# A change to a kernel

A Trainium2 kernel in raw Bass. Each change is traced through the code before it is run; then its result is given, and at the end why.

## The inputs

From the reference program:

~~~python
kernel_name = 'mk_metaformer_d2_conv_nhwc768_r4_fcccb0'
~~~

The reference program's inputs, by name, type and shape:

~~~text
x: float32 [8, 16, 16, 192]
L0_conv_qkv_w: float32 [576, 192]
L0_conv_qkv_b: float32 [576]
L0_conv_proj_w: float32 [192, 192]
L0_conv_proj_b: float32 [192]
L0_conv_rel_pos_h: float32 [27, 16]
L0_conv_rel_pos_w: float32 [27, 16]
L0_ffn_Wg: float32 [192, 8]
L0_ffn_bg: float32 [8]
L0_ffn_W1: float32 [8, 192, 768]
L0_ffn_b1: float32 [8, 768]
L0_ffn_W2: float32 [8, 768, 192]
L0_ffn_b2: float32 [8, 192]
L1_conv_qkv_w: float32 [144, 48]
L1_conv_proj_w: float32 [192, 192]
L1_conv_proj_b: float32 [192]
L1_ffn_gate_w: float32 [8, 192]
L1_ffn_w1: float32 [8, 192, 768]
L1_ffn_b1: float32 [8, 768]
L1_ffn_w2: float32 [8, 768, 192]
L1_ffn_b2: float32 [8, 192]
~~~

## The kernel

This version passes the check below. Parts that the changes do not touch are left out, as marked.

~~~python
from contextlib import ExitStack
import concourse.bass as bass
from concourse import mybir
F32 = mybir.dt.float32
F32R = mybir.dt.float32r
BF16 = mybir.dt.bfloat16
F16 = mybir.dt.float16
I32 = mybir.dt.int32
ALU = mybir.AluOpType
ACT = mybir.ActivationFunctionType
AX = mybir.AxisListType
P = 128
IMGS, SIDE, C = 8, 16, 192
PIX = SIDE * SIDE
T = IMGS * PIX
# ... lines 16 to 18 left out
BT = T // BLKS
TPB = BT // P
NEG = -float(2 ** 30)
WS, NH, HD = 14, 12, 16
WA = WS * WS
WAH = WA // 2
# ... lines 25 to 27 left out
NB = 2 * NB1
# ... lines 29 to 43 left out
GRP, GCH = 4, C // 4
SPU = 8
E, F, FT = 8, 768, 768 // P
SLOTS = 42
MT = (2 * T - E) // P + E
KA, KB = P, C - P
W1C, W2C = 2 * F, FT * C
LN_EPS = (1e-6, 1e-5, 1e-6, 1e-5)
def build(nc, a, out):
    ctx = ExitStack()
    with ctx:
# ... lines 55 to 63 left out
        yd = [dram(f"yd{l}", [2 * T, C]) for l in range(2)]
        qkvd = dram("qkvd", [HD, 3 * len(DIL) * SPU, GRP, PIX])
        y1d = dram("y1d", [GRP * len(DIL) * SPU, PIX, HD])
        x_sb = sb("x_sb", [P, TILES, C])
        xnT = sb("xnT", [P, 4096])
        xnT_v = xnT[0:KC, :].rearrange("p (k t) -> p k t", k=2)
        xn = sb("xn", [P, 2, TPB, C])
        cst = sb("cst", [P, a["cst"].shape[1]])
        wv0 = sb("wv0", [KC, 2, C])
        wp = [sb(f"wp{l}", [KC + 1, 2, C]) for l in range(2)]
        bv0 = sb("bv0", [P, C])
# ... lines 75 to 77 left out
        b1s = [sb(f"b1s{l}", [P, E * FT]) for l in range(2)]
# ... lines 79 to 96 left out
        te = sb("te", [1, SLOTS], I32)
# ... lines 98 to 102 left out
        ps = ctx.enter_context(nc.psum_tensor("ps", [P, 8, 512], F32))
        at = 0
        CST, CST_AT = {}, {}
        for name, n in (("ident", 128), ("rev", E), ("lt", E * E), ("tok", TILES), ("iots", SLOTS), ("ones", 1), ("power", 1),
# ... lines 107 to 109 left out
        ident = CST["ident"]
# ... lines 111 to 122 left out
        def xt_(word, shape, parts=P):
            n = 1
            for s in shape:
                n *= s
            v = xnT[0:parts, word:word + n]
            names = "abcd"[:len(shape)]
            if len(shape) > 1:
                v = v.rearrange(f"p ({' '.join(names)}) -> p {' '.join(names)}",
                                **{k: s for k, s in zip(names, shape)})
            return v
        src_hi = ar(0, [3, BT]).bitcast(F32R)
        src_lo = ar(3 * BT, [3, BT]).bitcast(F32R)
        rel_hi = ar(6 * BT, [3, BT]).bitcast(F32R)
        rel_lo = ar(9 * BT, [3, BT]).bitcast(F32R)
        src_w = ar(12 * BT, [3, BT])
        rel_w = ar(15 * BT, [3, BT])
        pa = [ar(9216 + 1144 * i, [2, 2 * WA]) for i in range(EXPS)]
        pb = [ar(9216 + 1144 * i + 784, [3, NB]) for i in range(EXPS)]
        v0 = [ar(16080 + 1020 * i, [5, NH, VW]) for i in range(2)]
        relt = [ar(18120 + 1568 * i, [WS, H0 * WS]) for i in range(2)]
        ck, cq, cpt = ar(9216, [BT]), ar(9728, [BT]), ar(10240, [PADS])
        kq, kx = ar(10480, [NH]), ar(10492, [NH])
        vpad = rt[:, 2048:2048 + NH * VW].rearrange("p (h n) -> p h n", h=NH)
        o_tok = rt[:, 1232:2000].rearrange("p (t h c) -> p t h c", t=TPB, c=HD)
        osb = rt[:, 2252:2252 + BT]
        xnTb = [xt_(1024 * i, [2, BT], KC) for i in range(2)]
        qf = xt_(2048, [2, BT])
        ot = xt_(3072, [2, BT], KC + 1)
        wqk0 = rt[0:KC, 0:6 * P].rearrange("p (k m n) -> p k m n", k=2, m=3)
        mxa = rt[:, 768:792].rearrange("p (u q j) -> p u q j", u=2, q=4)
        mxb = rt[:, 792:798].rearrange("p (u j) -> p u j", u=2)
        rc = rt[:, 800:816].rearrange("p (t h) -> p t h", t=TPB)
        w1a = ar(0, [E, F])
        w1b = ar(E * F, [E, F // 2])
        w2s = ar(E * W1C, [E, FT, C])
        xn2 = w2s[:, E - 2:E].rearrange("p e f c -> p (e f c)")[:, 0:2 * TPB * C]\
            .rearrange("p (u t c) -> p u t c", u=2, t=TPB)
# ... lines 160 to 166 stand in the diff
        yt = ar(0, [TILES, 2, C])
        q0 = qq[:, :].rearrange("p (c h n) -> p c h n", c=CPB, h=HC)
        k0 = kk[:, :].rearrange("p (c h n) -> p c h n", c=CPB, h=HC)
        S = {}
        def s_(name):
            if name not in S:
                S[name] = sem(name)
            return S[name]
        def blocks_of(v):
            return v.rearrange("p (b i y x) -> p b i y x", b=BLKS, i=2, y=SIDE)
        block = ctx.enter_context(nc.Block())
        def normed(n, b):
            return xn[:, b % 2] if b < 2 or n % 2 == 0 else xn2[:, b % 2]
        first, rest = range(1), range(1, BLKS)
        TURNS = [(0, first), (0, rest), (1, range(BLKS - 1)), (1, range(BLKS - 1, BLKS))]
        TURNS += [(2, range(b, b + 1)) for b in range(BLKS)]
        TURNS += [(3, range(b, b + 1)) for b in range(BLKS)]
        def turn_of(n, bs):
            return TURNS.index((n, bs)) + 1
        def ln_moments(v, n, bs):
            turn = turn_of(n, bs)
            for b in bs:
                if n == 0:
                    v.wait_ge(s_(f"x_in{b}"), 16)
                for j in range(TPB):
                    last = nc.vector.bn_stats(stats[:, b, j, :], x_sb[:, b * TPB + j, :])
            last.then_inc(s_("ln_stats"), 1)
            v.wait_ge(s_("ln_stats"), turn)
            for b in bs:
                for j in range(TPB):
# ... lines 197 to 199 left out
            nc.vector.tensor_scalar(veps[:, bs[0]:bs[-1] + 1], mv[:, bs[0]:bs[-1] + 1, :, 1], LN_EPS[n], None, ALU.add)\
# ... lines 201 to 206 left out
        def ln_refine(v, n, bs):
# ... lines 208 to 214 left out
            nc.vector.scalar_tensor_tensor(r, w, 1.5, r, ALU.add, ALU.mult).then_inc(s_("ln_rstd"), 1)
# ... lines 216 to 237 left out
        def ln_transpose(pe, b):
# ... lines 239 to 241 left out
            for k in range(2):
                for j in range(TPB):
                    last = nc.tensor.transpose(ps[0:KC, b % 2 * 2 + k, j * P:(j + 1) * P],
                                               xn[:, b % 2, j, k * KC:(k + 1) * KC], ident)
# ... lines 246 to 255 left out
        def nx_transpose(pe, l, b):
# ... lines 257 to 263 left out
            for k in range(2):
                for j in range(TPB):
                    last = nc.tensor.transpose(ps[0:KC, nx_bank(l, b) + k, j * P:(j + 1) * P],
                                               normed(1, b)[:, j, k * KC:(k + 1) * KC], ident)
            last.then_inc(s_("nx_transposed"), 1)
        def nx_copy(act, l, b):
# ... lines 270 to 275 left out
            for half in range(2):
                cols = slice(half * BT // 2, (half + 1) * BT // 2)
# ... lines 278 to 359 left out
        def stores(kind):
            lo, hi = slice(0, H0), slice(H0, NH)
            q_hi, q_lo = slice(0, HD), slice(QLO, QLO + HD)
            k_hi, k_lo = slice(0, HD), slice(HD, 2 * HD)
            rh, rw = slice(QREL, QREL + WS), slice(QREL + WS, QREL + 2 * WS)
            lh, lw = slice(QRELLO, QRELLO + WS), slice(QRELLO + WS, QRELLO + 2 * WS)
# ... lines 366 to 378 left out
        def store(eng, kind, b):
            for to, rows, heads, src, m, p0, p1 in stores(kind):
                eng.dma_start(to[b, rows, heads].rearrange("r h n -> h r n"), src[p0:p1, m].bitcast(F32))\
                    .then_inc(s_(f"{STORED[kind]}{b}"), 16)
        def first_matrices(sp, l, lo, hi):
            for e in range(lo, hi):
                sp.dma_start(w1a[:, e], a[f"w1a_{l}"][e]).then_inc(s_("w_in"), 16)
                sp.dma_start(w1b[:, e], a[f"w1b_{l}"][e]).then_inc(s_("w_in"), 16)
        def attn0_sync(sp):
            def load(b, cc):
# ... lines 389 to 396 left out
                hs = slice(cc * HC, (cc + 1) * HC)
# ... lines 398 to 428 left out
        def attn0_pool(pool):
            def heads_split(kind, b):
                m = int(kind[1])
                pool.wait_ge(s_(EMPTIED[kind, b][0]), EMPTIED[kind, b][1])
                if m < 2:
                    rows = P if m == 0 else P // 2
                    for o, s in zip(natural_pieces(qf[0:rows, m]), window_pieces(src_w[0:rows, m])):
# ... lines 436 to 442 left out
            def rel_split(kind, b):
                m = int(kind[1])
                rows = H0 * WS if m < 2 else P - HD // 2
                pool.wait_ge(s_(EMPTIED[kind, b][0]), EMPTIED[kind, b][1])
                nc.gpsimd.tensor_copy(rel_hi[0:rows, m], rel_w[0:rows, m]).then_inc(s_("rel_rounded"), 1)
                pool.wait_ge(s_("rel_rounded"), b * 3 + {"r0": 1, "r1": 2, "r2": 3}[kind])
                nc.gpsimd.tensor_tensor(rel_lo[0:rows, m], rel_w[0:rows, m], rel_hi[0:rows, m].bitcast(F32),
# ... lines 450 to 456 left out
            ln_power(pool, 0, first)
# ... lines 458 to 482 left out
        def attn0_vector(v):
# ... lines 484 to 497 left out
            def values(b, g):
                v.wait_ge(s_("misc_full"), FULL[f"v{g}", b])
                bank, hs = BANK[f"v{g}", b], slice(g * HG, (g + 1) * HG)
                bias = bv0[:].rearrange("p (h c) -> p h c", c=HD)[:, hs]
                nc.vector.tensor_tensor(v0[b % 2][0:WAH, 0:4, hs, 0:HD],
                                        ps[0:WAH, bank, 0:4 * KC].rearrange("p (k h c) -> p k h c", k=4, c=HD),
                                        bias[0:WAH].unsqueeze(1).broadcast_to([WAH, 4, HG, HD]), ALU.add)
                nc.vector.tensor_tensor(v0[b % 2][0:NB, 4, hs, 0:HD],
                                        ps[0:NB, bank, 4 * KC:5 * KC].rearrange("p (h c) -> p h c", c=HD),
                                        bias[0:NB], ALU.add).then_inc(s_("dve_emptied"), 1)
# ... lines 508 to 519 left out
            def residual(b, half):
                v.wait_ge(s_("misc_full"), FULL[f"p{half}", b])
                xs = x_sb[:, b * TPB + 2 * half:b * TPB + 2 * half + 2, :]
                nc.vector.tensor_tensor(xs, xs, ps[:, BANK[f"p{half}", b], 0:2 * C].rearrange("p (t c) -> p t c", t=2), ALU.add)\
# ... lines 524 to 574 left out
        def attn0_tensor(pe):
            mm = nc.tensor.matmul
# ... lines 577 to 579 left out
            def transposes(b, k):
# ... lines 581 to 583 left out
                for j in range(TPB):
                    last = nc.tensor.transpose(ps[0:KC, BANK[f"x{k}", b], j * P:(j + 1) * P],
                                               xn[:, b % 2, j, k * KC:(k + 1) * KC], ident)
                last.then_inc(s_("misc_full"), 1)
            def queries_and_keys(b, m):
                pe.wait_ge(s_(EMPTIED["x1", b][0]), EMPTIED["x1", b][1])
                bank_free(pe, f"t{m}", b)
                for k in range(2):
                    last = mm(ps[:, BANK[f"t{m}", b], :], wqk0[:, k, m, :], xnTb[b % 2][:, k, :],
# ... lines 593 to 595 left out
            def relative(b, m, piece):
# ... lines 597 to 600 left out
                for at in PIECES[piece]:
                    for w in range(2):
                        if m < 2 and w != m:
                            continue
                        rows, r0 = (P, 0) if m < 2 else (P // 2, w * (P // 2))
                        cols = H0 * WS if m < 2 else P // 2 if w == 0 else P // 2 - HD // 2
                        q = qf[0:rows, m // 2].rearrange("p (i y x) -> p i y x", i=2, y=SIDE)
# ... lines 608 to 612 left out
                        last = mm(o, relt[w][0:rows, at, 0:cols], q, start=True, stop=True)
                if piece == 3:
                    last.then_inc(s_("misc_full"), 1)
            def values(b, g):
                bank_free(pe, f"v{g}", b)
                for k in range(5):
                    rows = NB if k == 4 else WAH
                    for kc in range(2):
                        last = mm(ps[0:rows, BANK[f"v{g}", b], k * KC:(k + 1) * KC],
                                  xnTb[b % 2][:, kc, k * WAH:k * WAH + rows],
                                  wv0[:, kc, g * KC:(g + 1) * KC], start=kc == 0, stop=kc == 1)
                last.then_inc(s_("misc_full"), 1)
            def scores_for_max(H, u):
# ... lines 626 to 632 left out
                if u < 2:
                    for c in range(2):
                        at = u * WA + c * WAH
                        last = mm(ps[0:WAH, SM + u, c * WA:(c + 1) * WA], q[:, at:at + WAH], k[:, u * WA:(u + 1) * WA],
                                  start=True, stop=True)
                else:
                    mm(ps[0:NB, SM + u, 0:NB], q[:, 2 * WA:BT], k[:, 2 * WA:BT], start=True, stop=True)
                    last = mm(ps[0:NB, SM + u, NB:NB + PADS], q[:, 2 * WA:BT], p_, start=True, stop=True)
                last.then_inc(s_("sm_done"), 1)
            def scores(H, u):
# ... lines 643 to 650 left out
                if u < 2:
                    for c in range(2):
                        at = u * WA + c * WAH
                        last = mm(ps[0:WAH, bank, c * WA:(c + 1) * WA], k[:, at:at + WAH], q[:, u * WA:(u + 1) * WA],
                                  start=True, stop=True)
                else:
                    rhs = q[:, 2 * WA:BT]
                    mm(ps[0:NB, bank, 0:NB], k[:, 2 * WA:BT], rhs, start=True, stop=True)
                    for c in range(2):
                        last = mm(ps[0:NB, bank, (c + 1) * NB:(c + 2) * NB], p_[:, c * NB:(c + 1) * NB], rhs,
                                  start=True, stop=True)
                last.then_inc(s_("st_done"), 1)
            def values_product(n, part):
# ... lines 664 to 670 left out
                for i in range(2 if part == 0 else 0):
                    for kc in range(2):
                        for j in range(HP):
                            mm(out_rows(j)[:, i * WA:(i + 1) * WA], v_[0:WAH, 2 * i + kc, g * HP + j],
                               pa[(n * HP + j) % EXPS][0:WAH, i, kc * WA:(kc + 1) * WA],
                               start=(i, kc) == (0, 0), stop=False, skip_group_check=True)
                for c in range(3 if part else 0):
                    for j in range(HP):
                        vs = v_[0:NB, 4, g * HP + j] if c == 0 else vpad[0:NB, g * HP + j]
                        last = mm(out_rows(j)[:, 2 * WA:BT], vs, pb[(n * HP + j) % EXPS][0:NB, c],
                                  start=False, stop=c == 2, skip_group_check=True)
                if part:
                    last.then_inc(s_("pv_done"), 1)
            def token_major(b, g):
                bank_free(pe, f"w{g}", b)
                pe.wait_ge(s_("os_ready"), b * (NH // HP) + g + 1)
                for t in range(TPB):
                    last = nc.tensor.transpose(ps[:, BANK[f"w{g}", b], t * P:t * P + OROWS], osb[0:OROWS, t * P:(t + 1) * P],
                                               ident[0:OROWS, 0:OROWS])
                last.then_inc(s_("misc_full"), 1)
            def transposed_maxima(G):
                bank_free(pe, "m", G)
                pe.wait_ge(s_("max_done"), (G + 1) * HC * UNITS)
                for k in range(4):
                    nc.tensor.transpose(ps[0:HC, BANK["m", G], k * WAH:(k + 1) * WAH], mxa[0:WAH, G % 2, k, :],
                                        ident[0:WAH, 0:WAH])
                nc.tensor.transpose(ps[0:HC, BANK["m", G], 2 * WA:BT], mxb[0:NB, G % 2, :], ident[0:NB, 0:NB])\
                    .then_inc(s_("misc_full"), 1)
            def transposed_outputs(b, g):
                bank_free(pe, f"o{g}", b)
                pe.wait_ge(s_(EMPTIED[f"w{g + 1}", b][0]), EMPTIED[f"w{g + 1}", b][1])
                for t in range(TPB):
                    last = nc.tensor.transpose(ps[0:KC, BANK[f"o{g}", b], t * P:(t + 1) * P],
                                               o_tok[:, t, g * HG:(g + 1) * HG].rearrange("p h c -> p (h c)"), ident)
                last.then_inc(s_("misc_full"), 1)
            def projection(b, half):
                pe.wait_ge(s_(EMPTIED["o1", b][0]), EMPTIED["o1", b][1])
                bank_free(pe, f"p{half}", b)
                for u in range(2):
                    at = (2 * half + u) * P
                    for k in range(2):
                        last = mm(ps[:, BANK[f"p{half}", b], u * C:(u + 1) * C], ot[0:KC + 1 - k, k, at:at + P], wp[0][0:KC + 1 - k, k, :],
# ... lines 713 to 715 left out
            def keep_clock(bank, n):
                for _ in range(n):
                    mm(ps[:, bank, :], filler[:, 0:P], filler, start=True, stop=True)
# ... lines 719 to 851 left out
            mm(ps[:, PV, :], ident, cst[:, 0:BT], start=True, stop=True)
            router_logits(pe, 0, 2)
        def attn0_scalar(act):
# ... lines 855 to 877 left out
            def copy_relative(b, m):
                rows = H0 * WS if m < 2 else P - HD // 2
# ... lines 880 to 882 left out
                for o, s in zip(window_pieces(rel_w[0:rows, m]), natural_pieces(ps[0:rows, BANK[f"r{m}", b], :])):
# ... lines 884 to 929 left out
                        round_heads(b + 2, 0)
                    if s == 7:
                        round_heads(b + 2, 2)
                    if s == 11:
                        copy_relative(b + 2, 1)
            def slot_b(b, s):
                if b and s == 1:
                    copy_outputs(b - 1, 0)
                if b + 2 < BLKS and s == 8:
                    copy_relative(b + 2, 0)
            def slot_c(b, s):
                n = (b * STEPS + s) // HP - 1
                if n >= 0 and s % HP == 1:
                    copy_products(n)
                if b and s == 3:
                    copy_outputs(b - 1, 1)
            for b in range(BLKS):
                for s in range(STEPS):
                    H = b * NH + s
                    exponentials(H, 0)
                    if H:
                        slot_c(b if s else b - 1, s - 1 if s else STEPS - 1)
                    exponentials(H, 1)
                    slot_a(b, s)
                    exponentials(H, 2)
                    slot_b(b, s)
            copy_outputs(BLKS - 1, 0)
            copy_products(GROUPS - 1)
            nx_copy(act, 0, 0)
            copy_outputs(BLKS - 1, 1)
# ... lines 960 to 978 stand in the diff
        hc = xnT[:, 3072:3072 + (P * PIECE + SLOTS * PIECE + COLS) // 2]
        hc16 = hc.bitcast(F16)
        rows16 = hc16[:, 0:P * PIECE].rearrange("p (n c) -> p n c", c=PIECE)
        slots16 = hc16[:, P * PIECE:(P + SLOTS) * PIECE].rearrange("p (s c) -> p s c", c=PIECE)
        tok16 = hc16[:, (P + SLOTS) * PIECE:(P + SLOTS) * PIECE + COLS].rearrange("p (q c) -> p q c", c=PIECE)
        def moe_sync(sp, l):
            if l == 0:
                sp.wait_ge(s_("pv_done"), GROUPS)
            else:
                sp.wait_ge(s_("y1_out"), 16 * 4 * len(DIL))
                sp.dma_start(hc, a["hc"]).then_inc(s_("hc_in"), 16)
                first_matrices(sp, l, 0, E)
            for e in range(E - 2):
                sp.dma_start(w2s[:, e], a[f"w2_{l}"][e]).then_inc(s_("w_in"), 16)
            if l == 0:
                sp.wait_ge(s_("misc_full"), FULL["p1", BLKS - 1])
                sp.dma_start(hc, a["hc"]).then_inc(s_("hc_in"), 16)
            for u in range(2):
                sp.wait_ge(s_(f"xn_kept{u}"), 16 * 4 * (l + 1))
            sp.wait_ge(s_("nx_transposed"), (l + 1) * BLKS)
            for e in range(E - 2, E):
                sp.dma_start(w2s[:, e], a[f"w2_{l}"][e]).then_inc(s_("w_in"), 16)
            sp.dma_start(b2s.rearrange("p e c -> p (e c)"), a[f"b2_{l}"]).then_inc(s_("w_in"), 16)
            for r in range(3):
                sp.wait_ge(s_(f"scattered{r}"), 16 * TRIPS * (l + 1))
            for b in range(BLKS):
                sp.dma_start(yt[:, b * TPB:(b + 1) * TPB],
                             yd[l].rearrange("(t p k) c -> p t k c", p=P, k=2)[:, b * TPB:(b + 1) * TPB])\
                    .then_inc(s_(f"y_in{b}"), 16)
        def moe_vector(v, l):
# ... lines 1009 to 1045 left out
            step(vec.tensor_tensor(logits, ps[:, LOGITS, 0:TILES * E].rearrange("p (t e) -> p t e", e=E),
                                   bg[l][:].unsqueeze(1).broadcast_to([P, TILES, E]), ALU.add))
            for k, (src, value) in enumerate(((logits, top), (masked, second))):
# ... lines 1049 to 1053 left out
                if k == 0:
                    vec.tensor_tensor(shifted, logits, per_token(top), ALU.subtract).then_inc(s_("shifted"), 1)
                    step(vec.scalar_tensor_tensor(masked, hot[:, 0], -1e30, logits, ALU.mult, ALU.add))
# ... lines 1057 to 1060 left out
            step(vec.tensor_scalar(counts.bitcast(I32), ps[:, RANKS, COLS * E:COLS * E + E], float(P - 1), None, ALU.add))
# ... lines 1062 to 1065 left out
            step(vec.tensor_reduce(first_tile, below, AX.X, ALU.add))
            vec.tensor_tensor(end, first_tile, tiles, ALU.add)
            step(vec.tensor_scalar(base, first_tile, float(P), None, ALU.mult))
            step(vec.tensor_tensor(slot, ps[:, RANKS, 0:COLS * E].rearrange("p (c e) -> p c e", e=E), per_column(base),
                                   ALU.add))
            step(vec.tensor_tensor(slot, slot, hot_flat, ALU.mult))
            step(vec.tensor_reduce(pos, slot, AX.X, ALU.add))
# ... lines 1073 to 1083 left out
            vec.tensor_tensor(ids, slots16.unsqueeze(1).broadcast_to([P, PIECES1, SLOTS, PIECE]),
                              slab16.unsqueeze(2).broadcast_to([P, PIECES1, SLOTS, PIECE]), ALU.is_equal)\
                .then_inc(s_("tilehot"), 1)
            rows_hot(0)
            v.wait_ge(s_("tilehot"), l + 1)
            vec.tensor_tensor(ids, ids, tok16.unsqueeze(2).broadcast_to([P, PIECES1, SLOTS, PIECE]), ALU.mult)\
                .then_inc(s_("hots_ready"), 1)
            for i in range(1, COLS // PIECE):
                rows_hot(i).then_inc(s_("hots_ready"), 1)
            step(vec.tensor_tensor(over, CST["iots"][0:1].unsqueeze(2).broadcast_to([1, SLOTS, E - 1]),
                                   end[0:1, 0:E - 1].unsqueeze(1).broadcast_to([1, SLOTS, E - 1]), ALU.is_ge))
            v.wait_ge(s_("tables_mm"), l + 1)
            step(vec.tensor_copy(low, ps[:, TABLES, SLOTS:2 * SLOTS]))
            step(vec.tensor_tensor(table, ps[:, TABLES, 0:SLOTS], low, ALU.add))
            vec.tensor_scalar(gidx[:], table, -1.0, 0.0, ALU.add, ALU.max).then_inc(s_("routed"), 1)
            step(vec.tensor_reduce(owner, over, AX.X, ALU.add))
            vec.tensor_copy(te[:], owner).then_inc(s_("te_ready"), 1)
            step(vec.tensor_scalar(low, low, 0.0, None, ALU.is_gt))
            vec.tensor_scalar(empty, table, 0.0, 4.0 * T, ALU.is_equal, ALU.mult)
            step(vec.scalar_tensor_tensor(twice, table, 2.0, low, ALU.mult, ALU.add))
            step(vec.scalar_tensor_tensor(sidx[:], twice, -2.0, empty, ALU.add, ALU.add))
            v.wait_ge(s_("exp_gates"), l + 1)
            step(vec.tensor_reduce(total, ex, AX.X, ALU.add))
            step(vec.reciprocal(gw[:, 0], total))
            step(vec.tensor_tensor(place, ex, hot[:, 1], ALU.mult))
            step(vec.tensor_reduce(share, place, AX.X, ALU.add))
            step(vec.tensor_tensor(gw[:, 1], share, gw[:, 0], ALU.mult))
            if l == 1:
                step(vec.tensor_tensor(total, gw[:, 0], gw[:, 1], ALU.add))
                step(vec.tensor_scalar(total, total, 1e-9, None, ALU.add))
                step(vec.reciprocal(total, total))
# ... lines 1115 to 1150 stand in the diff
                v.wait_ge(s_(f"y_in{b}"), 16 * (l + 1))
                for k in range(2):
                    if k:
                        v.wait_ge(s_("first_added"), l * BLKS + b + 1)
                    for t in range(b * TPB, (b + 1) * TPB):
                        last = vec.scalar_tensor_tensor(x_sb[:, t], yt[:, t, k], gw[:, k, t:t + 1], x_sb[:, t],
                                                        ALU.mult, ALU.add)
                    last.then_inc(s_("combined" if k else "first_added"), 1)
                if l == 0:
                    v.wait_ge(s_("combined"), b + 1)
                    ln_moments(v, 2, range(b, b + 1))
                    if b:
                        block_scales(v, 2, b - 1)
            if l == 0:
                block_scales(v, 2, BLKS - 1)
        def moe_tensor(pe, l):
            n0 = l * MT
            mm = nc.tensor.matmul
            if l == 0:
                nx_transpose(pe, l, BLKS - 1)
                router_logits(pe, l, BLKS - 1)
            else:
                nx_transpose(pe, l, 0)
                for b in range(BLKS):
                    if b + 1 < BLKS:
                        nx_transpose(pe, l, b + 1)
                    mm(ps[:, 5, 0:BT // 2], ident, cst[:, 0:BT // 2], start=True, stop=True)
                    router_logits(pe, l, b)
            pe.wait_ge(s_("hot_ready"), l + 1)
            flat = hotb_v.rearrange("p c e -> p (c e)")
            for h in range(2):
                last = mm(ps[:, TOTALS, h:h + 1], flat[:, h * P:(h + 1) * P], onesb[:, 0:1], start=True, stop=True)
            last.then_inc(s_("totals_mm"), 1)
            mm(ps[:, RANKS, 0:COLS * E], trib, flat, start=True, stop=False, skip_group_check=True)
            pe.wait_ge(s_("totals_out"), l + 1)
            for h in range(2):
                last = mm(ps[:, RANKS, 0:COLS * E + E], totb[:, h], maskb[:, h], start=False, stop=h == 1,
                          skip_group_check=True)
            last.then_inc(s_("ranks_mm"), 1)
            for _ in range(6):
                mm(ps[:, 0, :], ident, cst[:, 0:BT], start=True, stop=True)
            for c in range(COLS):
                if c % PIECE == 0:
                    pe.wait_ge(s_("hots_ready"), (l * COLS + c) // PIECE + 1)
                k = c // TILES
                last = mm(ps[:, TABLES, k * SLOTS:(k + 1) * SLOTS], rowhot[:, c // PIECE, :, c % PIECE],
                          ids[:, c // PIECE, :, c % PIECE],
                          start=c % TILES == 0, stop=c % TILES == TILES - 1)
            last.then_inc(s_("tables_mm"), 1)
            for _ in range(4):
# ... lines 1201 to 1238 stand in the diff
            act.wait_ge(s_("shifted"), l + 1)
            nc.scalar.activation(rt[:, 4 * TILES * E:5 * TILES * E], rt[:, 2 * TILES * E:3 * TILES * E], ACT.Exp)\
                .then_inc(s_("exp_gates"), 1)
# ... lines 1242 to 1249 stand in the diff
                for f in range(FT):
# ... lines 1251 to 1258 stand in the diff
            def held(kind, before):
                pool.wait_ge(s_(f"held{kind}"), before)
                nc.gpsimd.tensor_tensor(credit[0:1, 12 + kind:13 + kind], credit[0:1, 0:1], credit[0:1, 0:1], ALU.add)\
                    .then_inc(s_(f"held{kind}"), 1)
            def gather(n, r):
                nc.gpsimd.tensor_copy(gcur[:, r:r + 1], gidx[:, bass.ds(n - n0, 1)]).then_inc(s_("gcur_ready"), 1)
                pool.wait_ge(s_("gcur_ready"), n + 1)
                held(1, n)
                nc.gpsimd.indirect_dma_start(out=xg[r], out_offset=None, in_=xnd[l],
                                             in_offset=bass.IndirectOffsetOnAxis(ap=gcur[:, r:r + 1], axis=0))\
                    .then_inc(s_(f"gathered{r}"), 16)
            def scatter(n, r):
                pool.wait_ge(s_("y_ready"), n + 1)
                held(2, n)
                nc.gpsimd.tensor_copy(scur[:, r:r + 1], sidx[:, bass.ds(n - n0, 1)]).then_inc(s_("scur_ready"), 1)
                pool.wait_ge(s_("scur_ready"), n + 1)
                held(3, n)
                nc.gpsimd.indirect_dma_start(out=yd[l], out_offset=bass.IndirectOffsetOnAxis(ap=scur[:, r:r + 1], axis=0),
                                             in_=ys[r], in_offset=None, bounds_check=2 * T - 1, oob_is_err=False)\
                    .then_inc(s_(f"scattered{r}"), 16)
            n0 = l * MT
            for b in range(BLKS):
                if l == 0 and b in (0, BLKS - 1):
                    ln_power(pool, 1, range(BLKS - 1) if b == 0 else range(b, BLKS))
                if l == 1 and b == 0:
                    for turn in range(BLKS):
                        ln_power(pool, 3, range(turn, turn + 1))
                pool.wait_ge(s_("nx_ready"), l * BLKS + b + 1)
                rows = xnd[l][b * BT:(b + 1) * BT].rearrange("(t p) c -> p t c", p=P)
                for cols, src in ((slice(0, C), slice(0, C)), (slice(C, 2 * P), slice(KA, C))):
                    pool.dma_start(rows[:, :, cols], normed(1, b)[:, :, src]).then_inc(s_(f"xn_kept{b % 2}"), 16)
            for u in range(2):
                pool.wait_ge(s_(f"xn_kept{u}"), 16 * 4 * (l + 1))
# ... lines 1292 to 1307 stand in the diff
        NEIGH = [(dy, dx) for dx in (0, -1, 1) for dy in (-1, 0, 1)]
        NN = len(NEIGH)
        LAST_FIRST = range(len(DIL) - 1, -1, -1)
        TERMS = 6
        def position(i):
            return len(DIL) - 1 - i
        def halo(d):
            return QR + 2 * d
        def columns(d, dx):
            return max(0, -dx * d), SIDE - d * abs(dx)
        k1, v1, k_edges = [], [], []
        at1 = 0
        for d in DIL:
            n = HD * halo(d) * SIDE
            for views, home in ((k1, kk), (v1, qq)):
                rows_ = home[:, at1:at1 + n].rearrange("p (c y x) -> p c y x", c=HD, x=SIDE)
                views.append(rows_.bitcast(F32))
                k_edges += [rows_[0:32, :, 0:d, :], rows_[96:P, :, QR + d:QR + 2 * d, :]]
            at1 += n
        q_home = [pk[:, :, :].rearrange("p h n -> p (h n)").bitcast(F32)[:, k * HD * QPIX:(k + 1) * HD * QPIX] for k in range(2)]
        q_home.append(xn[:, :, :, :].rearrange("p u t c -> p (u t c)")[:, 0:HD * QPIX])
        q1 = [home.rearrange("p (c y x) -> p c y x", c=HD, x=SIDE) for home in q_home]
        stage = ar(0, [QKV_UNITS, GRP * PIX], KC)
        prod = ar(QKV_UNITS * GRP * PIX, [NN, HD, QPIX])
        term = [ar(k * HD * QPIX, [HD, QPIX]) for k in range(TERMS)]
        second_term = ar(TERMS * HD * QPIX, [HD, QPIX])
        acc = [ar((TERMS + 1 + i) * HD * QPIX, [QPIX * HD]) for i in range(3)]
        yl = xt_(0, [TILES, C])
        sc = [rt[:, i * NN * QPIX:(i + 1) * NN * QPIX] for i in range(3)]
        mx1 = rt[:, 3 * NN * QPIX:3 * NN * QPIX + QPIX]
# ... lines 1338 to 1346 left out
        def store_qkv(eng, phase):
            for k in range(STORES):
                unit, n = STORES * phase + k, ((2 - phase) * STORES + k) * UNIT
                eng.wait_ge(s_("qkv_staged"), 2 * unit + 2)
                eng.dma_start(qkvd[:, n:n + UNIT].rearrange("c n g x -> c n (g x)"), stage[:, unit])\
                    .then_inc(s_(f"qkv_out{phase}"), 16)
        def load_qkv(eng, i, t):
# ... lines 1354 to 1357 left out
            for quarter in range(4):
# ... lines 1359 to 1362 left out
                eng.dma_start(to.rearrange("p c y x -> p c (y x)"), src[:, :, lo * SIDE:hi * SIDE])\
# ... lines 1364 to 1375 left out
        def attn1_sync(sp):
# ... lines 1377 to 1392 left out
            flat = y1d.rearrange("s n c -> (s n c)").rearrange("(t p c) -> p t c", p=P, c=C)
# ... lines 1394 to 1404 left out
        def attn1_vector(v):
# ... lines 1406 to 1433 left out
            def weights(i):
                pos = position(i)
                v.wait_ge(s_("ex_ready"), pos + 1)
                vec.tensor_reduce(sm1[i], sc[i].rearrange("p (n x) -> p x n", n=NN), AX.X, ALU.add).then_inc(s_("norm"), 1)
# ... lines 1438 to 1455 left out
            def values(i):
# ... lines 1457 to 1463 left out
                for col in range(3):
# ... lines 1465 to 1472 left out
                    vec.tensor_tensor(in_columns(a_, i, 3 * col), in_columns(a_, i, 3 * col), in_columns(second_term, i, 3 * col),
                                      ALU.add).then_inc(s_("pv_term"), 1)
# ... lines 1475 to 1491 left out
            for b in range(BLKS):
# ... lines 1493 to 1495 left out
                nc.vector.tensor_tensor(xs, xs, ps[:, u:u + 2, 0:2 * C].rearrange("p h (t c) -> p h t c", t=2), ALU.add)\
# ... lines 1497 to 1502 left out
        def attn1_tensor(pe):
            mm = nc.tensor.matmul
            for b in range(BLKS):
                ln_transpose(pe, b)
            for t in range(2 * QKV_UNITS):
# ... lines 1508 to 1513 left out
                for g in range(2):
                    at = (2 * pair + g) * BT + image * PIX
                    last = mm(ps[0:KC, 4 + pair, g * PIX:(g + 1) * PIX], wqkv1[:, u % 3, :], xnT_v[:, u // 3, at:at + PIX],
                              start=True, stop=True)
                last.then_inc(s_("qkv_mm"), 1)
            def channel_sums(i):
# ... lines 1520 to 1522 left out
                for col in range(3):
                    pe.wait_ge(s_("qk_prod"), 3 * pos + col + 1)
                    to = ps[:, SCORES[pos][col // 2], col % 2 * 3 * QPIX:(col % 2 + 1) * 3 * QPIX]
                    for c in range(HD):
                        last = mm(to.rearrange("p (n x) -> p n x", n=3), ident, prod[:, 3 * col:3 * col + 3, c, :],
# ... lines 1528 to 1530 left out
            def neighbour_sums(i):
                pos = position(i)
                terms = [n // 3 for n in range(NN)] if pos == 0 else [n // 2 for n in range(6)]
                for k, col in enumerate(terms):
# ... lines 1535 to 1538 left out
                    for half in range(2):
                        cs = slice(half * HD // 2, (half + 1) * HD // 2)
                        src = term[m % TERMS][:, cs].rearrange("p c (y x) -> p (c y) x", x=SIDE)[:, :, x0:x0 + w]
                        dst = ps[:, SUMS[pos] + half, :].rearrange("p (r x) -> p r x", x=SIDE)[:, :, x0:x0 + w]
                        last = mm(dst, ident, src, start=k == 0, stop=k == len(terms) - 1, skip_group_check=True)
# ... lines 1544 to 1550 left out
            def transpose(b):
                pe.wait_ge(s_(f"yl_in{b}"), 16)
                if b >= 2:
                    pe.wait_ge(s_("yT_ready"), b - 1)
                for k in range(2):
                    for j in range(TPB):
                        last = nc.tensor.transpose(ps[0:KC, 4 + b % 2 * 2 + k, j * P:(j + 1) * P],
                                                   yl[:, b * TPB + j, k * KC:(k + 1) * KC], ident)
                last.then_inc(s_("yl_mm"), 1)
            def project(b):
# ... lines 1561 to 1566 left out
                for j in range(TPB):
                    for k in range(2):
                        last = nc.tensor.matmul(ps[:, b % 2 * 2 + j // 2, j % 2 * C:(j % 2 + 1) * C],
# ... lines 1570 to 1572 left out
            for _ in range(12):
                nc.tensor.matmul(ps[:, 4, :], ident, cst[:, 0:BT], start=True, stop=True)
# ... lines 1575 to 1579 left out
        def attn1_scalar(act):
# ... lines 1581 to 1589 left out
            def copy_scores(i):
                pos = position(i)
                for bank, cols, count in ((SCORES[pos][0], slice(0, 6 * QPIX), 2), (SCORES[pos][1], slice(6 * QPIX, NN * QPIX), 3)):
# ... lines 1593 to 1664 left out
        def _(v):
            nc.vector.memset(rt[:, 2304:2304 + BT], 1.0).then_inc(s_("filler_ready"), 1)
            ln_moments(v, 0, first)
            ln_refine(v, 0, first)
# ... lines 1669 to 1685 left out
            nc.vector.tensor_tensor(pk[0:R_MAX + 1], cpt[0:R_MAX + 1].unsqueeze(1).broadcast_to([R_MAX + 1, NH, PADS]),
                                    kx[0:R_MAX + 1].unsqueeze(2).broadcast_to([R_MAX + 1, NH, PADS]), ALU.add)\
# ... lines 1688 to 1725 left out
def layout(i):
# ... lines 1727 to 1729 left out
    o = {"x": i["x"].reshape(T, C)[tok]}
    def halves(w):
        return np.ascontiguousarray(w.reshape(2, KC, -1).transpose(1, 0, 2))
    def rows(b):
        return np.ascontiguousarray(np.broadcast_to(b.reshape(1, -1), (P, b.size)))
    w, b = i["L0_conv_qkv_w"], i["L0_conv_qkv_b"]
    cols = np.r_[0:H0 * HD, H0 * HD:C, C + H0 * HD:2 * C, C:C + H0 * HD]
# ... lines 1737 to 1739 left out
    for r in (R_HI, R_DUP, R_LO):
        kb[r:r + HD] = b[C:2 * C].reshape(NH, HD).T
    o["kb0"] = kb
    o["wv0"], o["bv0"] = halves(w[2 * C:].T), rows(b[2 * C:])
# ... lines 1744 to 1750 left out
    o["wp0"], o["bp0"] = halves(i["L0_conv_proj_w"].T), i["L0_conv_proj_b"].reshape(1, C)
    o["wp1"], o["bp1"] = halves(i["L1_conv_proj_w"].T), i["L1_conv_proj_b"].reshape(1, C)
# ... lines 1753 to 1756 left out
    o["wg0"], o["bg0"] = halves(i["L0_ffn_Wg"]), rows(i["L0_ffn_bg"])
    o["wg1"], o["bg1"] = halves(i["L1_ffn_gate_w"].T), np.zeros((P, E), f)
    for l, n in enumerate((("L0_ffn_W1", "L0_ffn_b1", "L0_ffn_W2", "L0_ffn_b2"),
                           ("L1_ffn_w1", "L1_ffn_b1", "L1_ffn_w2", "L1_ffn_b2"))):
        o[f"w1a_{l}"] = i[n[0]][:, :KA]
        w = i[n[0]][:, KA:].reshape(E, KB, FT // 2, 2, P).transpose(0, 3, 1, 2, 4)
        o[f"w1b_{l}"] = w.reshape(E, P, F // 2)
        o[f"b1_{l}"] = i[n[1]].reshape(E, FT, P).transpose(2, 0, 1).reshape(P, E * FT)
        o[f"w2_{l}"] = np.ascontiguousarray(i[n[2]].reshape(E, FT, P, C).transpose(0, 2, 1, 3))
        o[f"b2_{l}"] = rows(i[n[3]])
# ... lines 1767 to 1778 left out
    py, px = np.divmod(np.arange(WA), WS)
# ... lines 1780 to 1807 left out
        np.eye(P, dtype=f), np.tile((E - e).astype(f), (P, 1)), np.tile((e[None, :] < e[:, None]).astype(f).reshape(-1), (P, 1)),
# ... lines 1809 to 1812 left out
def kernel(**inputs):
# ... lines 1814 to 1820 left out
    out = nc.dram_tensor("out_x", [T, C], F32, kind="ExternalOutput").ap()
    build(nc, aps, out)
    result = run_bass_kernel_spmd(nc, [{f"in_{k}": v for k, v in arrays.items()}], core_ids=[0])
    natural = np.empty_like(result.results[0]["out_x"])
    natural[window_tokens()] = result.results[0]["out_x"]
    return natural.reshape(IMGS, SIDE, SIDE, C)
~~~

## The check

Each version is built for the chip and then run in the instruction-level simulator with its race detector on. The run must end, and the outputs must be finite and agree with the reference within bounds. A version can fail by a data race, a semaphore race, a deadlock, NaN or inf, wrong values, a read of memory that it has not written, or a refusal by the build. The simulator fills memory that was never written with NaN and refuses most reads of bytes that still belong to an earlier tile.

## Change 1, to the kernel above

~~~diff
--- before.py
+++ after.py
@@ -160,7 +160,7 @@
         wcura = [xt_(F * r, [F]) for r in range(3)]
         wcurb = [rt[:, F // 2 * r:F // 2 * (r + 1)] for r in range(3)]
         hidT = [ar(E * F * 3 // 2 + F * r, [FT, P]) for r in range(3)]
-        xgT = xt_(3 * F, [2, P])
+        xgT = [xt_(3 * F if r == 0 else 3 * F + 8 * P + C + 2 * P * (r - 1), [2, P]) for r in range(3)]
         xg = [xt_(3 * F + 2 * P * (r + 1), [2 * P]) for r in range(3)]
         ys = [xt_(3 * F + 8 * P, [C])] + [rt[:, 3 * F + C * r:3 * F + C * (r + 1)] for r in range(2)]
         b2s = xn[:, :, :, :].rearrange("p u t c -> p (u t) c")
@@ -960,19 +960,18 @@
             nx_copy(act, 0, 1)
             nx_copy(act, 0, 2)
         RANKS, TOTALS, TABLES, PIECE = 5, 6, 7, 8
-        DOWN, XT = 6, 7
+        XT = 3 * P
         TRIPS = MT // 3
         COLS = 2 * TILES
         def hidden(r, f):
             return ps[:, 2 * r + f % 2, f // 2 * P:(f // 2 + 1) * P]
-        def tripled(eng, body):
-            for r in range(3):
-                body(0, r, r == 0, False)
+        def product(r):
+            return ps[:, 6 + r % 2, r // 2 * 2 * P:r // 2 * 2 * P + C]
+        def grouped(eng, body):
+            body(0, True, False)
             with eng.Fori(1, TRIPS - 1) as trip:
-                for r in range(3):
-                    body(trip, r, False, False)
-            for r in range(3):
-                body(TRIPS - 1, r, False, True)
+                body(trip, False, False)
+            body(TRIPS - 1, False, True)
         PIECES1 = COLS // PIECE
         rowhot = xnT[:, 0:COLS * P // 2].bitcast(F16).rearrange("p (q n c) -> p q n c", q=PIECES1, c=PIECE)
         ids = xnT[:, 2048:2048 + COLS * SLOTS // 2].bitcast(F16).rearrange("p (q s c) -> p q s c", q=PIECES1, c=PIECE)
@@ -1115,36 +1114,43 @@
                 step(vec.tensor_tensor(gw[:], gw[:], total.unsqueeze(1).broadcast_to([P, 2, TILES]), ALU.mult))
             ROUTE_STEPS[0] = count[0] if l == 0 else ROUTE_STEPS[0]
             n0 = l * MT
-            def gathered(n):
+            def gathered(n, r):
                 v.wait_ge(s_("trx_done"), n + 1)
-                vec.tensor_copy(xgT, ps[:, XT, 0:2 * P].rearrange("p (k n) -> p k n", k=2))\
-                    .then_inc(s_("xgT_ready"), 1)
+                vec.tensor_copy(xgT[r], ps[:, 2 * r:2 * r + 2, XT:XT + P]).then_inc(s_("xgT_ready"), 1)
             def result(n, trip, r):
                 e = v.value_load(te[0:1, bass.ds(n - n0, 1)], min_val=0, max_val=E - 1)
                 v.wait_ge(s_("down_done"), n + 1 + 2)
                 v.wait_ge(s_(f"scattered{r}"), (trip + l * TRIPS) * 16)
-                vec.tensor_tensor(ys[r], ps[:, DOWN, 0:C], b2s[:, e, :], ALU.add).then_inc(s_("y_ready"), 1)
-            def expert_weights(n, trip, r, wait=True):
+                vec.tensor_tensor(ys[r], product(r), b2s[:, e, :], ALU.add).then_inc(s_("y_ready"), 1)
+            def weights_upper(n, r, first=False):
                 e = v.value_load(te[0:1, bass.ds(n - n0, 1)], min_val=0, max_val=E - 1)
-                if wait:
+                if not first:
+                    v.wait_ge(s_("upper_done"), n - 2)
+                vec.tensor_copy(wcura[r], w1a[:, e, :]).then_inc(s_("wcura_ready"), 1)
+            def weights_lower(n, r, first=False):
+                e = v.value_load(te[0:1, bass.ds(n - n0, 1)], min_val=0, max_val=E - 1)
+                if not first:
                     v.wait_ge(s_("up_done"), n - 2)
-                vec.tensor_copy(wcura[r], w1a[:, e, :])
-                vec.tensor_copy(wcurb[r], w1b[:, e, :]).then_inc(s_("wcur_ready"), 1)
-            def body(trip, r, first, last):
-                n = n0 + trip * 3 + r
-                if not (last and r >= 1):
-                    expert_weights(n + 2, trip + (r > 0), (r + 2) % 3, not (first and r == 0))
-                if not (last and r == 2):
-                    gathered(n + 1)
-                if not (first and r == 0):
-                    result(n - 1, trip - (r == 0), (r - 1) % 3)
+                vec.tensor_copy(wcurb[r], w1b[:, e, :]).then_inc(s_("wcurb_ready"), 1)
+            def body(trip, first, last):
+                n = n0 + trip * 3
+                if not last:
+                    for r in range(3):
+                        weights_upper(n + 3 + r, r)
+                    for r in range(3):
+                        weights_lower(n + 3 + r, r)
+                    for r in range(3):
+                        gathered(n + 3 + r, r)
+                for r in range(3):
+                    result(n + r, trip, r)
             v.wait_ge(s_("w_in"), 16 * 25 * (l + 1))
             v.wait_ge(s_("te_ready"), l + 1)
-            for r in range(2):
-                expert_weights(n0 + r, 0, r, False)
-            gathered(n0)
-            tripled(v, body)
-            result(n0 + MT - 1, TRIPS - 1, 2)
+            for r in range(3):
+                weights_upper(n0 + r, r, True)
+                weights_lower(n0 + r, r, True)
+            for r in range(3):
+                gathered(n0 + r, r)
+            grouped(v, body)
             if l == 0:
                 clear_columns(v)
             for b in range(BLKS):
@@ -1201,38 +1207,47 @@
                 mm(ps[:, 0, :], ident, cst[:, 0:BT], start=True, stop=True)
             def gathered(n, trip, r):
                 pe.wait_ge(s_(f"gathered{r}"), (trip + 1 + l * TRIPS) * 16)
-                pe.wait_ge(s_("xgT_ready"), n)
-                nc.tensor.transpose(ps[:, XT, 0:P], xg[r][:, 0:KA], ident)
-                nc.tensor.transpose(ps[:, XT, P:2 * P], xg[r][:, KA:2 * P], ident)\
+                nc.tensor.transpose(ps[:, 2 * r, XT:XT + P], xg[r][:, 0:KA], ident)
+                nc.tensor.transpose(ps[:, 2 * r + 1, XT:XT + P], xg[r][:, KA:2 * P], ident)\
                     .then_inc(s_("trx_done"), 1)
-            def down(n, r):
+            def upper(n, r):
+                pe.wait_ge(s_("xgT_ready"), n + 1)
+                pe.wait_ge(s_("wcura_ready"), n + 1)
+                for f in range(FT):
+                    last = mm(hidden(r, f), wcura[r][:, f * P:(f + 1) * P], xgT[r][:, 0, :], start=f < 2, stop=False,
+                              skip_group_check=True)
+                last.then_inc(s_("upper_done"), 1)
+            def lower(n, r):
+                pe.wait_ge(s_("wcurb_ready"), n + 1)
+                for f in range(FT):
+                    rows = slice(f % 2 * KB, (f % 2 + 1) * KB)
+                    last = mm(hidden(r, f), wcurb[r][rows, f // 2 * P:(f // 2 + 1) * P], xgT[r][rows, 1, :], start=False,
+                              stop=f >= FT - 2, skip_group_check=True)
+                last.then_inc(s_("up_done"), 1)
+            def down(n, r, first):
                 e = pe.value_load(te[0:1, bass.ds(n - n0, 1)], min_val=0, max_val=E - 1)
                 pe.wait_ge(s_("hid_ready"), n + 1)
-                pe.wait_ge(s_("y_ready"), n)
+                if not first:
+                    pe.wait_ge(s_("y_ready"), n - 2)
                 for f in range(FT):
-                    last = mm(ps[:, DOWN, 0:C], hidT[r][:, f, :], w2s[:, e, f, :], start=f == 0, stop=f == FT - 1)
+                    last = mm(product(r), hidT[r][:, f, :], w2s[:, e, f, :], start=f == 0, stop=f == FT - 1)
                 last.then_inc(s_("down_done"), 1)
-            def body(trip, r, first, last_):
-                n = n0 + trip * 3 + r
-                pe.wait_ge(s_("xgT_ready"), n + 1)
-                pe.wait_ge(s_("wcur_ready"), n + 1)
-                for f in range(FT):
-                    mm(hidden(r, f), wcura[r][:, f * P:(f + 1) * P], xgT[:, 0, :], start=f < 2, stop=False,
-                       skip_group_check=True)
-                for f in range(FT):
-                    rows = slice(f % 2 * KB, (f % 2 + 1) * KB)
-                    last = mm(hidden(r, f), wcurb[r][rows, f // 2 * P:(f // 2 + 1) * P], xgT[rows, 1, :], start=False,
-                              stop=f >= FT - 2, skip_group_check=True)
-                last.then_inc(s_("up_done"), 1)
-                if not (last_ and r == 2):
-                    gathered(n + 1, trip + (r == 2), (r + 1) % 3)
-                if not (first and r == 0):
-                    down(n - 1, (r - 1) % 3)
+            def body(trip, first, last):
+                n = n0 + trip * 3
+                for r in range(3):
+                    upper(n + r, r)
+                for r in range(3):
+                    lower(n + r, r)
+                if not last:
+                    for r in range(3):
+                        gathered(n + 3 + r, trip + 1, r)
+                for r in range(3):
+                    down(n + r, r, first)
             pe.wait_ge(s_("w_in"), 16 * 25 * (l + 1))
             pe.wait_ge(s_("te_ready"), l + 1)
-            gathered(n0, 0, 0)
-            tripled(pe, body)
-            down(n0 + MT - 1, 2)
+            for r in range(3):
+                gathered(n0 + r, 0, r)
+            grouped(pe, body)
         def moe_scalar(act, l):
             if l == 0:
                 nx_copy(act, l, BLKS - 1)
@@ -1242,8 +1257,7 @@
             if l == 0:
                 clear_edges(act)
             nc.scalar.activation(credit[0:1, 8:9], credit[0:1, 0:1], ACT.Gelu)
-            def body(trip, r, first, last):
-                n = l * MT + trip * 3 + r
+            def hidden_units(n, r):
                 e = act.value_load(te[0:1, bass.ds(n - l * MT, 1)], min_val=0, max_val=E - 1)
                 act.wait_ge(s_("up_done"), n + 1)
                 act.wait_ge(s_("down_done"), n)
@@ -1251,8 +1265,11 @@
                     last = nc.scalar.activation(hidT[r][:, f, :], hidden(r, f), ACT.Gelu,
                                                 bias=b1s[l][:, bass.ds(e * FT + f, 1)])
                 last.then_inc(s_("hid_ready"), 1)
+            def body(trip, first, last):
+                for r in range(3):
+                    hidden_units(l * MT + trip * 3 + r, r)
             act.wait_ge(s_("te_ready"), l + 1)
-            tripled(act, body)
+            grouped(act, body)
             if l == 0:
                 nc.scalar.activation(credit[0:1, 8:9], credit[0:1, 0:1], ACT.Exp)
         def moe_pool(pool, l):
@@ -1292,16 +1309,19 @@
             pool.wait_ge(s_("routed"), l + 1)
             for r in range(3):
                 gather(n0 + r, r)
-            def body(trip, r, first, last):
-                n = n0 + trip * 3 + r
+            def body(trip, first, last):
+                n = n0 + trip * 3
                 if not last:
-                    pool.wait_ge(s_("trx_done"), n + 1)
-                    held(0, n - l * 3)
-                    gather(n + 3, r)
+                    for r in range(3):
+                        pool.wait_ge(s_("trx_done"), n + r + 1)
+                        held(0, n + r - l * 3)
+                        gather(n + 3 + r, r)
                 if not first:
-                    scatter(n - 1, (r - 1) % 3)
-            tripled(pool, body)
-            scatter(n0 + MT - 1, 2)
+                    for r in range(3):
+                        scatter(n - 3 + r, r)
+            grouped(pool, body)
+            for r in range(3):
+                scatter(n0 + MT - 3 + r, r)
         QR = SIDE // 4
         QPIX = QR * SIDE
         QKV_UNITS = 12
~~~

### Trace

1. The hunks, in order.
 - Layout: `xgT` becomes three buffers in `xnT`.
 - Banks: `DOWN, XT = 6, 7` becomes column offset `XT = 3 * P` plus `product(r)` in banks 6 and 7. `tripled` becomes `grouped`.
 - Vector: weight copies split into `wcura_ready` and `wcurb_ready`, three tiles ahead. `gathered` reads `ps[:, 2 * r:2 * r + 2, XT:XT + P]`, and `result` reads `product(r)`.
 - Tensor: `upper`, `lower`, `gathered` and `down`, each over three tiles. New `upper_done`. The wait on `xgT_ready` inside `gathered` is gone.
 - Scalar: `hidden_units`, three per body.
 - Pool: three gathers, then three scatters, per body.

2. Sizes. T = 8·256 = 2048, so MT = 4088//128 + 8 = 39, TRIPS = 13, and 13·3 = 39. The last body has n = 36 to 38 in layer 0. SLOTS = 42 covers the table index.

3. SBUF words in `xnT`.
 - `wcura` takes 0–2304, `xgT[0]` 2304–2560, `xg` 2560–3328 and `ys[0]` 3328–3520.
 - `xgT[1]` starts at 2304+1024+192 = 3520 and ends at 3776. `xgT[2]` runs 3776–4032, under 4096.
 - Do these overwrite live data? `hc` spans 3072 to 3072+(1024+336+32)/2 = 3768, so `xgT[1]` overlaps it. The printed readers of `slots16` and `tok16` are Vector instructions ahead of the copies, and their products feed PE tables behind `v.wait_ge(s_("tables_mm"), l + 1)`.
 - `rowhot` (0–2048) and `ids` (2048–2720) are read by PE before that same increment. The prologue's third `wcura` write is therefore behind it too.

4. Weight buffers. `weights_upper(n + 3 + r, r)` waits for `upper_done` at n+r+1, the completion of `upper(n + r)`. For tile 3 that value is 1, for tile 20 it is 18, for tile 38 it is 36. `weights_lower` waits on `up_done` likewise. PE waits for `wcura_ready` and `wcurb_ready` at n+1, and both counts rise in tile order. The prologue skips the wait. In layer 1 the earlier layer has finished by then, through the scatters and `y_in`.

5. `xgT[r]` reuse. The Vector copy for tile n+3+r waits for `trx_done` at n+r+4. The transposes stand after all `lower` matmuls on PE, and the Trainium skill's tensor engine page says matmuls complete in program order, so the old reads are over. `upper` waits for `xgT_ready` at n+1. This buffer is ordered.

6. Count of `down_done`. `result(n)` waits for n+3 while only n+1 products exist by then. The unchanged `n + 1 + 2` fits two increments outside the printed MoE lines; those lines are left out. With that offset, `act.wait_ge(s_("down_done"), n)` means `down(n - 3)` is complete, which frees `hidT[r]`. It does not cover anything PE does in the current trip.

7. Can the regrouped loops lock? Trip 1, n = 3.
 - PE `upper` and `lower` need copies made in Vector trip 0 ahead of its results.
 - PE `gathered(6)` needs Pool's gather, which needs `trx_done` 4, already given in trip 0.
 - PE `down(3)` needs `hid_ready` 4 and `y_ready` 1, given by `result(0)`.
 - Vector `result(3)` needs `scattered0` at 16, from Pool's `scatter(0)` in trip 1, whose `y_ready` 1 is met.
 - In the last trip Pool scatters 33–35, then the tail scatters 36–38. No cycle appears.
 `held(0, n + r - l * 3)`: each layer makes 36 calls; layer 1 starts at 39−3 = 36. The counts agree.

8. Accumulation bits. In bank 2r, `upper` starts at f = 0 and clears the bank; f = 2 and 4 overwrite; `lower` adds. No transpose falls between them, since `gathered` follows all three `lower` calls. In bank 6, `down` r = 0 finishes before r = 2 issues its start. Clearing bits leaves data. The sums hold.

9. Who shares banks 0 to 5? `hidden(r, f)` occupies columns 0–384 of banks 2r and 2r+1. The transposes now write columns 384–512 of the same two banks. Trip 0, r = 0: PE runs `lower(0)`, and `up_done` reaches 1. Scalar passes `act.wait_ge(s_("up_done"), n + 1)` and begins six Gelu reads of banks 0 and 1. PE goes on through `lower(1)` and `lower(2)`, then to `gathered(3, 1, 0)`, whose only wait is `pe.wait_ge(s_(f"gathered{r}"), ...)`. It writes banks 0 and 1.
 Does a wait tie those transposes to Scalar? `hid_ready` is waited for only in `down`, after all the gathers. Scalar's `down_done` wait is for the prior trip. Neither direction is ordered. The same holds for r = 1 and r = 2, and in every non-last trip.

10. Does Vector add to it? `vec.tensor_copy(xgT[r], ps[:, 2 * r:2 * r + 2, XT:XT + P])` waits only for `trx_done`. Tile 3's copy may read banks 0 and 1, and tile 5's banks 4 and 5, while Scalar still reads hidden values there. Scalar has eighteen activations per trip, so banks 4 and 5 are read last, and PE's transposes are likely done long before. The Trainium skill's PSUM page makes any two engines in one bank and quadrant at one time a collision, disjoint columns and read against read included. All 128 partitions are used by both sides.

11. Bank 6. `product(0)` is columns 0–192 and `product(2)` columns 256–448. After `down(n)`, Vector's `result(n)` may read bank 6 while PE reaches `down(n + 2)`, which waits for `y_ready` at n, meaning `result(n - 1)`. That does not cover `result(n)`. A second unordered pair in one bank. In the first trip even the `y_ready` wait is skipped.

12. The replaced layout had none of this in its MoE loop: hidden in banks 0–5, `DOWN` in 6, `XT` in 7, with `y_ready` and `xgT_ready` waits before each rewrite. The printed passing `copy_scores` also takes a score bank only after both of its column groups are counted (`count` 2, then 3).

13. Operands. Each matmul and transpose output stays within one bank; `product(2)` ends at 448. The PSUM read across two banks is one Vector input. `result` has one PSUM and one SBUF input. All legal.

14. Weighing. Data bytes, counts and loops are ordered. What remains is the shared banks: Scalar's hidden reads against PE's transposes and Vector's `xgT` copies, and Vector's `result(n)` against `down(n + 2)`. No semaphore orders these, and the overlap is likely from the first trip. The forecast is a PSUM bank conflict reported as a data race; if only bytes were compared, the version would pass.

Verdict before the run: it fails with a data race (chance of passing: 35 in 100).

### Result

The version failed with a data race.

~~~text
PsumBankConflict: PSUM bank conflict (core 0): Activation READ(ps) and the earlier PE WRITE(ps) both use PSUM bank 0, partitions 0-31, and nothing orders them: the earlier instruction is PE instruction #1676 and engine Activation is only synchronized with PE instructions through #1663.
Prior Instruction I-4951 :  PE Matmult wait:S[gathered0]>=32 out=[dt.float32@ps_set+384:[[4096, 128], [1, 128]]] in=[dt.float32@cst_set:[[673, 128], [1, 128]], dt.float32@xnT_set+2560:[[4096, 128], [1, 128]]] start_tensor_calc=True stop_tensor_calc=True is_transpose=True tile_size=(128, 128) tile_position=(0, 0) 
Current Instruction I-7393 : ACT Activation out=[dt.float32@arena_set+9216:[[21504, 128], [1, 128]]] in=[dt.float32@ps_set:[[4096, 128], [1, 128]], dt.float32@b1s0_set:R[Activation_tmp_7391][[48, 128], [1, 1]], 1, 0] func=ActivationFunctionType.Gelu 
~~~

## Trying a fix

Step 9 found it: PE #1676 is the `gathered0>=32` transpose into bank 0 from column 384, against Scalar's Gelu read, synchronized only through #1663. The transposes need `hid_ready` first. Step 11's bank 6 pair, and `result(n + 2)` against the next trip's `down`, need stronger `y_ready` waits.

~~~diff
--- before.py
+++ after.py
@@ -1228,6 +1228,5 @@
                 e = pe.value_load(te[0:1, bass.ds(n - n0, 1)], min_val=0, max_val=E - 1)
                 pe.wait_ge(s_("hid_ready"), n + 1)
-                if not first:
-                    pe.wait_ge(s_("y_ready"), n - 2)
+                pe.wait_ge(s_("y_ready"), n - (r + 1) // 2)
                 for f in range(FT):
                     last = mm(product(r), hidT[r][:, f, :], w2s[:, e, f, :], start=f == 0, stop=f == FT - 1)
@@ -1241,4 +1240,5 @@
                 if not last:
                     for r in range(3):
+                        pe.wait_ge(s_("hid_ready"), n + r + 1)
                         gathered(n + 3 + r, trip + 1, r)
                 for r in range(3):
~~~

Each in-loop transpose now follows Scalar's reads of its two banks, and Vector's `xgT` copy follows through `trx_done`. `down` waits for the last `result` in its bank: n at r = 0, n - 1 at r = 2. The first waits are 0, 0 and 1. Vector copies the next inputs before its results, after PE's gathers, so no cycle appears. A conflict against a left-out line remains the main risk. Chance of passing: 84 in 100.

The patched version passed the check.

The run confirms that the bank conflict is gone and no new one shows; the patched version was not run on a chip. The patch cures the fault and keeps the regrouping, giving up the overlap of a tile's Gelu reads with the transposes into its banks, and of `result` with the next `down` in bank 6. The two hunks ran together, so neither is proven alone. The first waits 0, 0 and 1 are layer 0's; layer 1's are 39, 39 and 40.

## Why change 1 failed

The deciding rule is one bank and quadrant, whatever the columns: the message reports it, and the Trainium skill's PSUM page measures it. Before the change, hidden values, products and transposes lay in separate banks, and waits on `y_ready` and `xgT_ready` stood before each rewrite of a product or of the transposes. By that page an overlap on a chip raises `PSUM_COLLISION`, and colliding reads mostly get wrong data, so such an overlap would do harm on a chip too (not run).

The trace in hindsight. Step 9 decided it.

Step 12 is false in "only after both of its column groups": the first score bank holds two groups, the second only one (6·QPIX to 9·QPIX). Its waits are left out as well.

Step 6 guessed two `down_done` increments outside the printed lines. The patched version keeps `n + 1 + 2`, which fits the guess.

Step 11's second fault, `result(n)` against `down(n + 2)` in bank 6, is sound by the code but was not the reported pair. The step misses the pair over the trip's edge, `result(n + 2)` against `down(n + 3)`, in the same bank. The patched version orders both with `y_ready`. Step 10's Vector copy beside Scalar is ordered too: it waits for `trx_done`, and the in-loop transposes now wait for `hid_ready`.

To carry over. When a change places a second PSUM result in free columns of a bank in use, look for a semaphore ordering every pair of engines on that whole bank and quadrant, since disjoint columns do not separate them.
